# A change to a kernel

A Trainium2 kernel in Tile for eight cores. Each change is traced through the code before it is run; then its result is given, and at the end why.

## The inputs

From the reference program:

~~~python
kernel_name = 'mk_seq_preln_d2_jaxref_r8_9247a7'
~~~

The reference program's inputs, by name, type and shape, before any split over the cores:

~~~text
L0_attn_x: bfloat16 [16, 512, 128]
L0_attn_Wq: bfloat16 [128, 128]
L0_attn_bq: bfloat16 [128]
L0_attn_Wk: bfloat16 [128, 128]
L0_attn_bk: bfloat16 [128]
L0_attn_Wv: bfloat16 [128, 128]
L0_attn_bv: bfloat16 [128]
L0_attn_Wo: bfloat16 [128, 128]
L0_attn_bo: bfloat16 [128]
L0_ffn_rw1: bfloat16 [128, 512]
L0_ffn_rb1: bfloat16 [512]
L0_ffn_rw2: bfloat16 [512, 8]
L0_ffn_rb2: bfloat16 [8]
L0_ffn_W1: bfloat16 [8, 128, 512]
L0_ffn_b1: bfloat16 [8, 512]
L0_ffn_W2: bfloat16 [8, 512, 128]
L0_ffn_b2: bfloat16 [8, 128]
L1_attn_w_qkv: bfloat16 [128, 3072]
L1_attn_w_out: bfloat16 [1024, 128]
L1_attn_b_out: bfloat16 [128]
L1_attn_logit_scale: bfloat16 [16, 1, 1]
L1_ffn_phi_w: bfloat16 [2048, 128]
L1_ffn_phi_b: bfloat16 [2048]
L1_ffn_expert_w: bfloat16 [64, 128, 128]
L1_ffn_expert_b: bfloat16 [64, 128]
~~~

## The kernel

This version passes the check below. Parts that the changes do not touch are left out, as marked.

~~~python
import numpy as np
import ml_dtypes
from concourse import mybir
import concourse.bass as bass
from concourse.kernels.custom_comms.mesh import tile_mesh_allgather_device, tile_mesh_alltoall_device
BF = mybir.dt.bfloat16
F32 = mybir.dt.float32
HF = mybir.dt.float16
A = mybir.AluOpType
AF = mybir.ActivationFunctionType
AX = mybir.AxisListType
GROUPS = [list(range(8))]
LN2 = float(np.log(2.0))
LIM_A, LIM_L, LIM_S = 39.0, 75.0, 75.0
def input_shard_spec():
    c = ("core_a", "core_b", "hbm")
    return {
        "L0_attn_x": (c, None, None),
        "L1_ffn_expert_w": (c, None, None),
        "L1_ffn_expert_b": (c, None),
    }
def _consts():
    bf = ml_dtypes.bfloat16
    out = {}
    cols = []
    def put(name, a):
        a = np.asarray(a, np.float32)
        out[name] = (sum(x.shape[1] for x in cols), a.shape[1])
        cols.append(a)
    put("ident", np.eye(128))
    sel = np.zeros((128, 4, 4, 32))
# ... lines 32 to 45 left out
    rs = np.zeros((4, 2, 16, 2, 8, 2, 64))
# ... lines 47 to 53 left out
    pos = np.arange(512)
    tab = np.zeros((29, 2, 4, 512), np.float64)
    sel = np.zeros((29, 2, 4, 4, 32))
    for j in range(4):
        for a in range(7):
            sel[7 * j + a, :, :, j, 8 + a] = 1
        for g in range(4):
            for row, w, v in ((0, 1, pos - 63.5), (3, 0, -1.0 * pos)):
                r = slopes[4 * g + j] * np.sqrt(8.0) * v
                for s in range(3):
                    b = r.astype(bf).astype(np.float64)
                    r = r - b
                    tab[7 * j + row + s, w, g] = b
                    tab[7 * j + row + s, 1 - w, g] = 1
            tab[7 * j + 6, 1, g] = 1
    tab[28] = 1
    return out, c, tab.reshape(29, 4096).astype(bf), sel.reshape(29, 1024).astype(bf)
def kernel(tc, ins, outs):
    nc = tc.nc
    out = outs[0]
    idx, cnp, tabn, seln = _consts()
    cdram = nc.inline_tensor(cnp, name="kc_misc")
    tabd = nc.inline_tensor(tabn, name="kc_tab")
    seld = nc.inline_tensor(seln, name="kc_sel")
    V, S, G, T = nc.vector, nc.scalar, nc.gpsimd, nc.tensor
    mm = T.matmul
    with (
        tc.sbuf_pool(name="cst", bufs=1) as cp,
        tc.sbuf_pool(name="wrk", bufs=2) as wp,
        tc.psum_pool(name="ps", bufs=2) as pp,
    ):
        S.preload_act_table_set("natural_log_exp_and_others")
        def st_tile():
            return pp.tile([128, 2, 512], F32, name="st", tag="st", bufs=2)
        def mm_tile(dt=F32, shape=None):
            return pp.tile(shape or [128, 512], dt, name="mmt", tag="mm", bufs=2)
        def yb_tile(shape):
            return pp.tile(shape, F32, name="ybt", tag="yb", bufs=1)
        def acc_tile(dt=F32, shape=None):
            return pp.tile(shape or [128, 512], dt, name="acct", tag="acc", bufs=1)
        wz = cp.tile([128, 512], BF, name="wz")
        V.memset(wz[:], 0.0)
        def warm(n, tile_fn=mm_tile):
            ps = tile_fn(F32, [128, 512])
            with tc.high_priority(-1000000):
                for _ in range(n):
                    mm(ps[:], wz[:, 0:128], wz[:], start=True, stop=True)
        warm(44)
        x = [cp.tile([128, 4, 128], F32, name=f"x{b}") for b in range(2)]
        xin = cp.tile([128, 2, 4, 128], BF, name="xin")
        cst = cp.tile([128, cnp.shape[1]], BF, name="cst")
        wraw = cp.tile([128, 4, 128], BF, name="wraw")
        tab = wp.tile([29, 2, 4, 512], BF, name="tab", tag="e8", bufs=3)
        asel = wp.tile([29, 2, 4, 4, 32], BF, name="asel", tag="hx", bufs=4)
        def ldx(b):
            nc.sync.dma_start(out=xin[:, b], in_=ins["L0_attn_x"][b].rearrange("(p t) d -> p t d", t=4))
        def ldw(eng, i, n):
            eng.dma_start(out=wraw[:, i], in_=ins["L0_attn_" + n][:, :])
        nc1 = idx["rsel"][0]
        phr = wp.tile([128, 16, 128], BF, name="phr", tag="hx", bufs=4)
        ldx(0)
        S.dma_start(out=cst[:, 0:nc1], in_=cdram[:, 0:nc1])
        ldw(nc.sync, 0, "Wq")
        S.dma_start(out=asel[:].rearrange("p w g j d -> p (w g j d)"), in_=seld[:, :])
        ldw(nc.sync, 1, "Wk")
        S.dma_start(out=tab[:].rearrange("p w g f -> p (w g f)"), in_=tabd[:, :])
        ldx(1)
        ldw(nc.sync, 2, "Wv")
        for i, n in enumerate(("bq", "bk")):
            nc.sync.dma_start(out=asel[28:29, i, :, :, 0:8], in_=ins["L0_attn_" + n][:].rearrange("(o g j d) -> o g j d", o=1, g=4, d=8))
        nc.sync.dma_start(out=phr[:], in_=ins["L1_ffn_phi_w"][:, :].rearrange("(c p) d -> p c d", p=128))
        C = {k: cst[:, o:o + n] for k, (o, n) in idx.items()}
        ident = C["ident"]
        ident16 = cp.tile([128, 128], HF, name="ident16")
        V.tensor_copy(ident16[:], ident)
        brow = cp.tile([64, 128], BF, name="brow")
        G.memset(brow[:], 0.0)
        G.dma_start(out=brow[36:52], in_=ins["L1_ffn_phi_b"][:].rearrange("(a b) -> a b", b=128))
        G.dma_start(out=brow[54:55], in_=ins["L0_attn_bv"][:].rearrange("(a b) -> a b", b=128))
        rows = cp.tile([128, 3, 128], BF, name="rows")
        G.memset(rows[:], 0.0)
        ones = cp.tile([128, 128], BF, name="ones")
        G.memset(ones[:], 1.0)
        G.dma_start(out=rows[0:1, 0], in_=ins["L0_attn_bo"][:].rearrange("(a b) -> a b", a=1))
        G.dma_start(out=rows[0:1, 1], in_=ins["L1_attn_b_out"][:].rearrange("(a b) -> a b", a=1))
        G.dma_start(out=rows[0:1, 2, 0:8], in_=ins["L0_ffn_rb2"][:].rearrange("(a b) -> a b", a=1))
        b2r = cp.tile([16, 128], BF, name="b2r")
        G.memset(b2r[:], 0.0)
        G.dma_start(out=b2r[:].rearrange("(e s) d -> e s d", s=2)[:, 0], in_=ins["L0_ffn_b2"][:, :])
        lsb = cp.tile([128, 16], BF, name="lsb")
        G.dma_start(out=lsb[:], in_=ins["L1_attn_logit_scale"][:, :, :].rearrange("h a b -> (a b) h").to_broadcast([128, 16]))
        ebr = cp.tile([8, 128], BF, name="ebr")
        G.dma_start(out=ebr[:], in_=ins["L1_ffn_expert_b"][:, :])
        zd = nc.inline_tensor(np.zeros((1, 4096), ml_dtypes.bfloat16), name="kc_zero")
        W1r = wp.tile([128, 8, 512], BF, name="W1r", tag="e8", bufs=3)
        W1b = wp.tile([128, 8, 512], BF, name="W1b", tag="e8", bufs=3)
        rwr = wp.tile([128, 2, 512], BF, name="rwr", tag="pt", bufs=9)
# ... lines 151 to 159 left out
        rw2 = cp.tile([128, 4, 8], BF, name="rw2")
        nc.sync.dma_start(out=rw2[:], in_=ins["L0_ffn_rw2"][:, :].rearrange("(c p) e -> p c e", p=128))
        rw1 = cp.tile([128, 512], HF, name="rw1")
        W1 = cp.tile([128, 8, 512], HF, name="W1")
        W2 = cp.tile([128, 8, 4, 128], BF, name="W2")
        nc.sync.dma_start(out=W2[:], in_=ins["L0_ffn_W2"][:, :, :].rearrange("e (c p) d -> p e c d", p=128))
        wqkv = cp.tile([128, 3072], BF, name="wqkv")
        nc.sync.dma_start(out=wqkv[:], in_=ins["L1_attn_w_qkv"][:, :])
        wout = cp.tile([128, 8, 128], BF, name="wout")
        nc.sync.dma_start(out=wout[:], in_=ins["L1_attn_w_out"][:, :].rearrange("(c p) d -> p c d", p=128))
        ew = cp.tile([128, 8, 128], BF, name="ew")
        nc.sync.dma_start(out=ew[:], in_=ins["L1_ffn_expert_w"][:, :, :].rearrange("n d h -> d n h"))
        nc.sync.dma_start(out=cst[:, nc1:], in_=cdram[:, nc1:])
        epsT = cp.tile([128, 2], F32, name="epsT")
        V.memset(epsT[:, 0:1], 1e-5)
        V.memset(epsT[:, 1:2], 16.0 * LN2)
        eps, c16 = epsT[:, 0:1], epsT[:, 1:2]
        def layernorm(b, natural, src=None, aug=None, tile_fn=None, eng=None):
            src = x[b] if src is None else src
            st = wp.tile([128, 4, 6], F32, name="bnst", tag="bnst")
            mv = wp.tile([128, 4, 2], F32, name="bnmv", tag="bnmv")
            for t in range(4):
                V.bn_stats(st[:, t], src[:, t])
            for t in range(4):
                V.bn_aggr(mv[:, t], st[:, t])
            rs = wp.tile([128, 2, 4], F32, name="rs", tag="rs")
            S.activation(rs[:, 0], mv[:, :, 1], AF.Ln, bias=eps)
            S.activation(rs[:, 0], rs[:, 0], AF.Exp, scale=-0.5)
            V.scalar_tensor_tensor(rs[:, 1], mv[:, :, 0], -1.0, rs[:, 0], op0=A.mult, op1=A.mult)
            xn = wp.tile([128, 4, 128], HF, name="xn", tag="xn", bufs=2)
            for t in range(4):
                (eng or (V if t < 2 else G)).tensor_scalar(xn[:, t], src[:, t], rs[:, 0, t:t + 1], rs[:, 1, t:t + 1], op0=A.mult, op1=A.add)
            sv = None
            if aug:
                if aug == "keep":
                    sv = wp.tile([128, 4, 1], HF, name="sv", tag="sv")
                    G.tensor_copy(sv[:], xn[:, :, 127:128])
                G.memset(xn[:, :, 127:128], 1.0)
            ps = (tile_fn or mm_tile)(HF, [128, 4, 128])
            for t in range(4):
                T.transpose(ps[:, t], xn[:, t], ident16[:])
            if sv is not None:
                G.tensor_copy(xn[:, :, 127:128], sv[:])
            xnT = wp.tile([128, 512], HF, name="xnT", tag="xnT", bufs=3)
            if natural:
                V.tensor_copy(xnT[:].rearrange("d (p t) -> d t p", t=4), ps[:])
            else:
                V.tensor_copy(xnT[:].rearrange("d (t p) -> d t p", t=4), ps[:])
            return xn, xnT
        ln0 = [layernorm(b, True, xin[:, b], None, acc_tile, V) for b in range(2)]
        for b in range(2):
            G.tensor_copy(x[b][:], xin[:, b])
        wpad = cp.tile([128, 2, 512], BF, name="wpad")
        wT = cp.tile([128, 2, 128], BF, name="wT")
        for i in range(2):
            ps = mm_tile()
            mm(ps[:], wraw[:, i], C["selpad"], start=True, stop=True)
            V.tensor_copy(wpad[:, i], ps[:])
        bcol = cp.tile([128, 64], F32, name="bcol")
        ps = mm_tile(BF, [128, 64])
        T.transpose(ps[:], brow[:], ident[0:64, 0:64])
        V.tensor_copy(bcol[:], ps[:])
        scl = cp.tile([128, 16], F32, name="scl")
        V.tensor_scalar_min(scl[:], lsb[:], float(np.log(100.0)))
        S.activation(scl[:], scl[:], AF.Exp)
        phT = cp.tile([128, 16, 128], HF, name="phT")
        phr16 = wp.tile([128, 16, 128], HF, name="phr16", tag="hx", bufs=4)
        def phi_prep():
            phr16 = wp.tile([128, 16, 128], HF, name="phr16", tag="hx", bufs=4)
            G.tensor_tensor(phr16[:], phr[:], phr[:, :, 127:128].to_broadcast([128, 16, 128]), op=A.subtract)
            G.tensor_copy(phr16[:, :, 127:128], bcol[:, 36:52].rearrange("p (c o) -> p c o", o=1))
            for hf in range(2):
                ps = mm_tile(HF, [128, 8, 128])
                for c in range(8):
                    T.transpose(ps[:, c], phr16[:, hf * 8 + c], ident16[:])
                (S.copy if hf else V.tensor_copy)(phT[:, hf * 8:hf * 8 + 8], ps[:])
        def moe_prep():
            V.tensor_tensor(rw1[:], rwr[:, 0], rwr[:, 1], op=A.subtract)
            for e in range(8):
                V.tensor_tensor(W1[:, e], W1r[:, e], W1b[:, e], op=A.subtract)
        E = [cp.tile([128, 2, 512], BF, name=f"E{i}") for i in range(16)]
        va0 = [cp.tile([128, 4, 16, 9], HF, name=f"va0_{b}") for b in range(2)]
        xsend = cp.tile([128, 8, 256], BF, name="xsend")
        ET = [E[0:8], E[8:16]]
        qk0 = [[E[8 + 4 * b + g][:].bitcast(HF) for g in range(4)] for b in range(2)]
        fl = cp.tile([128, 4], F32, name="fl")
        nrm = yb_tile([128, 2, 2, 16, 4])
        for b in range(2):
            xn, xnT = ln0[b]
            for g in range(4):
                ps = st_tile()
                for i in range(2):
                    mm(ps[:, i], wpad[:, i, g * 128:(g + 1) * 128], xnT[:], start=True, stop=False)
                    mm(ps[:, i], asel[:, i, g].rearrange("p j d -> p (j d)"), tab[:, i, g], start=False, stop=True)
                (S.copy if g % 2 else V.tensor_copy)(qk0[b][g], ps[:])
                sq = wp.tile([128, 2, 512], BF, name="sq", tag="sq", bufs=2)
                if g % 2:
                    V.tensor_tensor(sq[:], qk0[b][g], qk0[b][g], op=A.mult)
                else:
                    S.activation(sq[:], qk0[b][g], AF.Square)
                for i in range(2):
                    for t in range(4):
                        mm(nrm[:, i, b, 4 * g + t], sq[:, i, t * 128:(t + 1) * 128], C["blk8"], start=True, stop=True)
            if b == 0:
                ps = mm_tile(BF, [128, 2, 128])
                for i in range(2):
                    T.transpose(ps[:, i], wraw[:, 2 + i], ident)
                V.tensor_copy(wT[:], ps[:])
            G.memset(va0[b][:, :, :, 8:9], 1.0)
            ps = acc_tile()
            for kb in range(4):
                mm(ps[:, kb * 128:(kb + 1) * 128], xnT[:, kb * 128:(kb + 1) * 128], wT[:, 0], start=True, stop=True)
            V.tensor_copy(va0[b][:, :, :, 0:8], ps[:].rearrange("p (k h d) -> p k h d", k=4, d=8))
        phi_prep()
        moe_prep()
        V.reduce_max(fl[:, 0:2], nrm[:].rearrange("p i b t h -> p i (b t h)"), axis=AX.X)
        V.reduce_max(fl[:, 2:3], scl[:], axis=AX.X)
        sqp = wp.tile([128, 2048], BF, name="sqp", tag="hx", bufs=4)
        fs = cp.tile([128, 2], F32, name="fs")
        S.activation(sqp[:], phr[:].rearrange("p c d -> p (c d)"), AF.Square, accum_out=fs[:, 0:1])
        S.activation(sqp[:, 0:16], bcol[:, 36:52], AF.Square, accum_out=fs[:, 1:2])
        V.tensor_tensor(fl[:, 3:4], fs[:, 0:1], fs[:, 1:2], op=A.add)
        flh = cp.tile([128, 4], BF, name="flh")
        V.tensor_copy(flh[:], fl[:])
        pf = mm_tile(BF, [1, 4, 128])
        for i in range(4):
            T.transpose(pf[:, i], flh[:, i:i + 1], ident)
        fm = cp.tile([1, 4], F32, name="fm")
        V.reduce_max(fm[:], pf[:], axis=AX.X)
# ... lines 289 to 292 left out
        flag = cp.tile([1, 1], mybir.dt.int32, name="flag")
        V.tensor_scalar(flag[:], fm[:, 3:4], 1.0, None, op0=A.is_gt)
        unsafe = nc.values_load(flag[0:1, 0:1], min_val=0, max_val=1)
        def l0_shift(b, g):
            qk = qk0[b][g]
            sh = wp.tile([128, 4, 4, 32], HF, name="sh", tag="sq", bufs=2)
            m = wp.tile([128, 4, 4], F32, name="m0", tag="bnst")
            G.memset(sh[:], 0.0)
            for qb in range(4):
                n = (qb + 1) * 128
                for j in range(4):
# ... lines 304 to 306 left out
                    sb = wp.tile([128, 512], F32, name="sb", tag="hx", bufs=4)
# ... lines 308 to 316 left out
        def l0_attn(b, slow=False):
            va = va0[b]
            ao = wp.tile([128, 4, 128], HF, name="ao0", tag="k1", bufs=5)
            def pv(g, pts):
                acc = acc_tile(F32, [128, 4, 4, 9])
                for j in range(4):
                    pt, s, h = pts[j // 2], j % 2, 4 * g + j
                    for qb in range(4):
                        for kb in range(qb + 1):
                            sl, o = (kb, (qb - kb) * 128) if kb < 3 else (2, 256)
                            mm(acc[:, qb, j], pt[sl][:, s, o:o + 128], va[:, kb, h], start=(kb == 0), stop=(kb == qb))
                rc = wp.tile([128, 4, 4, 1], F32, name="rc0", tag="rc0")
                V.reciprocal(rc[:], acc[:, :, :, 8:9])
                V.tensor_tensor(ao[:, :, g * 32:(g + 1) * 32].rearrange("p q (j d) -> p q j d", d=8), acc[:, :, :, 0:8],
                                rc[:].to_broadcast([128, 4, 4, 8]), op=A.mult)
            prev = None
            for g in range(4):
                qk = qk0[b][g]
                if slow:
                    l0_shift(b, g)
                pts = []
                for j2 in range(2):
                    pt = [wp.tile([128, 2, 512], BF, name="pt0", tag="pt", bufs=9) for _ in range(3)]
                    pts.append(pt)
                    for sl in range(3):
                        st = st_tile()
                        parts = ((sl, 0, 512 - 128 * sl),) if sl < 2 else ((2, 0, 256), (3, 256, 128))
                        w = 512 if sl == 0 else 384
                        for kb, o, n in parts:
                            for s in range(2):
                                r = 32 * (2 * j2 + s)
                                mm(st[:, s, o:o + n], qk[r:r + 16, 1, kb * 128:kb * 128 + 128], qk[r:r + 16, 0, kb * 128:512],
                                   start=True, stop=True, tile_position=(r, 0))
                        src = st
                        if slow:
                            src = wp.tile([128, 2, 512], F32, name="sc0", tag="hx", bufs=4)
                            V.tensor_scalar_min(src[:, :, 0:w], st[:, :, 0:w], 200.0)
                        S.activation(pt[sl][:, :, 0:w], src[:, :, 0:w], AF.Exp, scale=float(1 / np.sqrt(8.0)))
                        if sl < 2:
                            v, pat = pt[sl][:, :, 0:128], [[0, 2], [1, 128]]
                        else:
                            v, pat = pt[sl][:].rearrange("p s (a k) -> p s a k", k=256)[:, :, :, 0:128], [[0, 2], [0, 2], [1, 128]]
                        G.affine_select(out=v, in_=v, pattern=pat, compare_op=A.is_ge, fill=0.0, base=0, channel_multiplier=-1)
                    if j2 == 0 and prev is not None:
                        pv(g - 1, prev)
                    yield 2.3
                prev = pts
            pv(3, prev)
            ps = acc_tile(HF, [128, 4, 128])
            for qb in range(4):
                T.transpose(ps[:, qb], ao[:, qb], ident16[:])
            aoT = wp.tile([128, 512], HF, name="aoT0", tag="k1", bufs=5)
            V.tensor_scalar(aoT[:], ps[:].rearrange("p a b -> p (a b)"), bcol[:, 54:55], None, op0=A.add)
            ps = acc_tile(F32, [128, 4, 128])
            for t in range(4):
                mm(ps[:, t], ones[:], rows[:, 0], start=True, stop=False)
                mm(ps[:, t], aoT[:].rearrange("e (p t) -> e t p", t=4)[:, t], wT[:, 1], start=False, stop=True)
            V.tensor_tensor(x[b][:], x[b][:], ps[:], op=A.add)
            yield 2
        def moe(b, ract):
            xn, xnT = layernorm(b, False, None, "drop")
            yield 2
            hr = wp.tile([128, 4, 512], HF, name="hr", tag="hx", bufs=4)
            for c in range(4):
                ps = mm_tile()
                mm(ps[:], rw1[:, c * 128:(c + 1) * 128], xnT[:], start=True, stop=True)
                if c % 2:
                    V.tensor_scalar_max(hr[:, c], ps[:], 0.0)
                else:
                    S.activation(hr[:, c], ps[:], AF.Relu)
            yield 2
            ps = mm_tile(F32, [128, 4, 8])
            for t in range(4):
                mm(ps[:, t], ones[:], rows[:, 2, 0:8], start=True, stop=False)
                for c in range(4):
                    mm(ps[:, t], hr[:, c, t * 128:(t + 1) * 128], rw2[:, c], start=False, stop=(c == 3))
            if b == 0:
                warm(16, lambda dt, sh: yb_tile(sh))
            sc = wp.tile([128, 4, 8], F32, name="sc", tag="sc")
            V.tensor_copy(sc[:], ps[:])
            srt = wp.tile([128, 4, 8], F32, name="srt", tag="srt")
            for t in range(4):
                V.max(srt[:, t], sc[:, t])
            e = wp.tile([128, 4, 8], F32, name="ge", tag="ge")
            V.tensor_tensor(e[:], sc[:], srt[:, :, 0:1].to_broadcast([128, 4, 8]), op=A.subtract)
            S.activation(e[:], e[:], AF.Exp)
            mk = wp.tile([128, 4, 8], F32, name="gm", tag="gm")
            V.tensor_tensor(mk[:], sc[:], srt[:, :, 1:2].to_broadcast([128, 4, 8]), op=A.is_ge)
            V.tensor_tensor(e[:], e[:], mk[:], op=A.mult)
            sm = wp.tile([128, 4, 1], F32, name="gs", tag="gs")
            V.reduce_sum(sm[:].rearrange("p a b -> p (a b)"), e[:], axis=AX.X)
            V.reciprocal(sm[:], sm[:])
            gate = wp.tile([128, 4, 8], F32, name="gate", tag="gate")
            V.tensor_tensor(gate[:], e[:], sm[:].to_broadcast([128, 4, 8]), op=A.mult)
            gb = wp.tile([128, 4, 8, 2], HF, name="gb", tag="gb")
            V.tensor_copy(gb[:], gate[:].rearrange("p t (e o) -> p t e o", o=1).to_broadcast([128, 4, 8, 2]))
            ps = mm_tile(HF, [16, 4, 128])
            for t in range(4):
                T.transpose(ps[:, t], gb[:, t].rearrange("p e s -> p (e s)"), ident16[:])
            gT = wp.tile([16, 4, 128], HF, name="gT", tag="gT")
            V.tensor_copy(gT[:], ps[:])
            yield 2
            y = yb_tile([128, 4, 128])
            prev = None
            def second(ex, h):
                for t in range(4):
                    if ex == 0:
                        mm(y[:, t], gT[:, t], b2r[:], start=(t == 0), stop=False, skip_group_check=True)
                    for c in range(4):
                        mm(y[:, t], h[:, c, t * 128:(t + 1) * 128], W2[:, ex, c], start=False, stop=(ex == 7 and c == 3), skip_group_check=True)
            for ex in range(8):
                h = wp.tile([128, 4, 512], HF, name="hx", tag="hx", bufs=4)
                ps = mm_tile()
                mm(ps[:], C["rsel"][0:16, ex * 128:(ex + 1) * 128], gT[:].rearrange("e t p -> e (t p)"), start=True, stop=True)
                xg = wp.tile([128, 512], HF, name="xg", tag="xg", bufs=2)
                V.tensor_tensor(xg[:], xnT[:], ps[:], op=A.mult)
                for c in range(4):
                    ps = mm_tile()
                    mm(ps[:], W1[:, ex, c * 128:(c + 1) * 128], xg[:], start=True, stop=True)
                    if c not in ract[ex]:
                        V.tensor_scalar_max(h[:, c], ps[:], 0.0)
                    else:
                        S.activation(h[:, c], ps[:], AF.Relu)
                if prev is not None:
                    second(*prev)
                prev = (ex, h)
                yield 2.5
            second(*prev)
            V.tensor_tensor(x[b][:], x[b][:], y[:], op=A.add)
            yield 1
        def pair(wide):
            if wide:
                st = st_tile()
                return [st[:, 0], st[:, 1]], [(st, slice(0, 2))]
            p = [mm_tile(F32, [128, 1, 512]) for _ in range(2)]
            return [p[0][:, 0], p[1][:, 0]], [(p[0], slice(0, 1)), (p[1], slice(1, 2))]
        def l1_pre(b, res, wide):
            xn, xnT = layernorm(b, False, tile_fn=acc_tile if wide else None)
            yield 3
            va = [wp.tile([128, 16, 65], HF, name="va1", tag="va1", bufs=8) for _ in range(4)]
            qk = [ET[b][i][:].bitcast(HF) for i in range(8)]
            res += [va, qk]
            ss = (acc_tile(F32, [128, 2, 8, 8]) if wide else yb_tile([128, 2, 8, 8]))
            for i in range(8):
                ps, parts = pair(wide)
                for w in range(2):
                    mm(ps[w], wqkv[:, w * 1024 + i * 128:w * 1024 + i * 128 + 128], xnT[:], start=True, stop=True)
                sq = wp.tile([128, 2, 512], BF, name="sq", tag="sq", bufs=2)
                for p, w in parts:
                    if i % 2 == 0:
                        V.tensor_copy(qk[i][:, w], p[:])
                        S.activation(sq[:, w], p[:], AF.Square)
                    else:
                        S.copy(qk[i][:, w], p[:])
                if i % 2:
# ... lines 472 to 484 left out
            rn = wp.tile([128, 2, 8, 8], F32, name="rn", tag="rn")
# ... lines 486 to 490 left out
            r4 = wp.tile([128, 4, 2, 32], BF, name="r4", tag="r4")
# ... lines 492 to 499 left out
            rT = wp.tile([64, 512], BF, name="rT", tag="rT")
            V.tensor_copy(rT[:], ps[:].rearrange("p a b -> p (a b)"))
            yield 3
            for i in range(8):
# ... lines 504 to 507 left out
                    mm(ps[w], C["rsel"][r:r + 32, o:o + 128], rT[r:r + 32], start=True, stop=True, tile_position=(r, 0))
                for p, w in parts:
                    if i % 2 == 0:
                        V.tensor_tensor(qk[i][:, w], qk[i][:, w], p[:], op=A.mult)
                    else:
                        sq = wp.tile([128, 2, 512], HF, name="sq", tag="sq", bufs=2)
# ... lines 514 to 516 left out
        def l1_attn(b, res, slow=False):
            va, qk = res
            ao = wp.tile([128, 4, 1024], HF, name="ao1", tag="e8", bufs=3)
            def pv(i, pts):
                for s in range(2):
                    h = 2 * i + s
                    acc = acc_tile(F32, [128, 4, 65])
                    for qb in range(4):
                        for kb in range(4):
                            mm(acc[:, qb], pts[kb][:, s, qb * 128:(qb + 1) * 128], va[kb][:, h], start=(kb == 0), stop=(kb == 3))
                    rc = wp.tile([128, 4, 1], F32, name="rc1", tag="rc1")
                    V.reciprocal(rc[:], acc[:, :, 64:65])
                    V.tensor_tensor(ao[:, :, h * 64:(h + 1) * 64], acc[:, :, 0:64], rc[:].to_broadcast([128, 4, 64]), op=A.mult)
            prev = None
            for i in range(8):
                pts = []
                if slow:
                    mrow = wp.tile([1, 2, 512], HF, name="mrow", tag="sq", bufs=2)
                    for s in range(2):
                        r = 64 * s
                        m = wp.tile([128, 4], F32, name="m1", tag="bnst")
                        for qb in range(4):
                            ps = mm_tile()
                            mm(ps[:], qk[i][r:r + 64, 0, qb * 128:(qb + 1) * 128], qk[i][r:r + 64, 1], start=True, stop=True, tile_position=(r, 0))
                            V.reduce_max(m[:, qb:qb + 1], ps[:], axis=AX.X)
                        mh = wp.tile([128, 4], HF, name="m1h", tag="bnmv")
                        V.tensor_scalar_mul(mh[:], m[:], -1.0)
                        ps = mm_tile(HF, [1, 4, 128])
                        for qb in range(4):
                            T.transpose(ps[:, qb], mh[:, qb:qb + 1], ident16[:])
                        V.tensor_copy(mrow[:, s], ps[:].rearrange("p a b -> p (a b)"))
                for kb in range(4):
                    st = st_tile()
                    for s in range(2):
                        r = 64 * s
                        mm(st[:, s], qk[i][r:r + 64, 1, kb * 128:(kb + 1) * 128], qk[i][r:r + 64, 0], start=True, stop=not slow, tile_position=(r, 0))
                    if slow:
                        for s in range(2):
                            mm(st[:, s], ones[0:1], mrow[:, s], start=False, stop=True)
                    pt = wp.tile([128, 2, 512], BF, name="pt1", tag="pt", bufs=9)
                    S.activation(pt[:], st[:], AF.Exp)
                    pts.append(pt)
                if prev is not None:
                    pv(*prev)
                prev = (i, pts)
                yield 3.7
            pv(*prev)
            po = acc_tile(F32, [128, 4, 128])
            for t in range(4):
                ps = mm_tile(HF, [128, 8, 128])
                for c in range(8):
                    T.transpose(ps[:, c], ao[:, t, c * 128:(c + 1) * 128], ident16[:])
                aoT = wp.tile([128, 8, 128], HF, name="aoT1", tag="aoT1")
                S.copy(aoT[:], ps[:])
                mm(po[:, t], ones[:], rows[:, 1], start=True, stop=False)
                for c in range(8):
                    mm(po[:, t], aoT[:, c], wout[:, c], start=False, stop=(c == 7))
            V.tensor_tensor(x[b][:], x[b][:], po[:], op=A.add)
            yield 5
        xt32 = []
        def slow_logits(xnT, t, k):
            ps = mm_tile()
            mm(ps[:], xnT[:, t * 128:(t + 1) * 128], phT[:, 4 * k:4 * k + 4].rearrange("p c s -> p (c s)"), start=True, stop=True)
            return ps[:].rearrange("p (n q) -> p n q", q=32)
        def soft(b, slow=False):
            ETs = ET[b]
            xn, xnT = layernorm(b, False, None, "keep")
            if b == 0:
                xt32.append(wp.tile([128, 16, 128], F32, name="xt32", tag="e8", bufs=3))
            yield 3
            if slow:
                mC = wp.tile([128, 4, 32], F32, name="mC", tag="rC")
                for t in range(4):
                    for k in range(4):
                        mk = wp.tile([128, 32], F32, name="mk", tag="bnst")
                        V.reduce_max((mk if k else mC[:, t])[:], slow_logits(xnT, t, k).rearrange("p n q -> p q n"), axis=AX.X)
                        if k:
                            V.tensor_tensor(mC[:, t], mC[:, t], mk[:], op=A.max)
                mCh = wp.tile([128, 4, 4, 32], HF, name="mCh", tag="k1", bufs=5)
# ... lines 596 to 599 left out
                mCT = wp.tile([128, 512], HF, name="mCT", tag="k1", bufs=5)
                V.tensor_copy(mCT[:], ps[:].rearrange("p a b -> p (a b)"))
            for k in range(4):
                for c2 in range(2):
# ... lines 604 to 608 left out
                    if slow:
                        src = wp.tile([128, 2, 512], F32, name="le", tag="hx", bufs=4)
# ... lines 611 to 614 left out
                D = wp.tile([128, 4, 512], BF, name="D", tag="hx", bufs=4)
                if slow:
                    for t in range(4):
                        L = slow_logits(xnT, t, k)
                        md = wp.tile([128, 2, 16, 1], F32, name="md", tag="rD")
                        V.reduce_max(md[:, 0].rearrange("p n o -> p (n o)"), L, axis=AX.X)
                        sb = wp.tile([128, 16, 32], F32, name="sbd", tag="hx", bufs=4)
# ... lines 622 to 626 left out
                else:
                    SD = mm_tile(F32, [128, 4, 16])
# ... lines 629 to 631 left out
                    rD = wp.tile([128, 4, 16], F32, name="rD", tag="rD")
# ... lines 633 to 650 left out
        def soft_c(b):
            et = ET[b]
            SC = mm_tile(F32, [128, 4, 32])
            for t in range(4):
                for c in range(16):
                    mm(SC[:, t], et[c // 2][:, c % 2, t * 128:(t + 1) * 128], C["sel32"], start=(c == 0), stop=(c == 15))
            rC = wp.tile([128, 4, 32], F32, name="rC", tag="rC")
            V.reciprocal(rC[:], SC[:])
            rCh = wp.tile([128, 4, 4, 32], BF, name="rCh", tag="k1", bufs=5)
            V.tensor_copy(rCh[:], rC[:].rearrange("p t (o q) -> p t o q", o=1).to_broadcast([128, 4, 4, 32]))
            ps = mm_tile(BF, [128, 4, 128])
            for t in range(4):
                T.transpose(ps[:, t], rCh[:, t].rearrange("p a b -> p (a b)"), ident)
            rcb = wp.tile([128, 1, 512], BF, name="rcb", tag="k1", bufs=5)
            V.tensor_copy(rcb[:, 0], ps[:].rearrange("p a b -> p (a b)"))
            yield 2
            for q in range(8):
                V.tensor_tensor(et[q][:], et[q][:], rcb[:].to_broadcast([128, 2, 512]), op=A.mult)
            yield 5
        def fast():
            xt32.clear()
            res = [[], []]
            half, quarter = (1, 3), (3,)
            streams = [
                [("A0", l0_attn(0), ()), ("A1", l0_attn(1), ()), ("P0", l1_pre(0, res[0], True), ("M0",)),
                 ("L0", l1_attn(0, res[0]), ()), ("L1", l1_attn(1, res[1]), ("P1",))],
                [("M0", moe(0, [quarter] * 8), ("A0",)), ("M1", moe(1, [half] * 8), ("A1",)), ("P1", l1_pre(1, res[1], False), ()),
                 ("S0", soft(0), ("L0",)), ("C0", soft_c(0), ()), ("S1", soft(1), ("L1",))],
            ]
            clock, done = [0.0, 0.0], set()
            while any(streams):
                ready = [i for i in range(2) if streams[i] and set(streams[i][0][2]) <= done]
                i = min(ready, key=lambda k: clock[k])
                name, gen, _ = streams[i][0]
                if len(ready) == 1 and streams[1 - i]:
                    clock[1 - i] = max(clock[1 - i], clock[i])
                try:
                    clock[i] += next(gen)
                except StopIteration:
                    done.add(name)
                    streams[i].pop(0)
        def slow():
            xt32.clear()
            for b in range(2):
                r = []
                for st in (l0_attn(b, True), moe(b, [(3,)] * 8), l1_pre(b, r, True), l1_attn(b, r, True), soft(b, True)):
                    for _ in st:
                        pass
            for _ in soft_c(0):
                pass
        with tc.If(unsafe == 0) as cond:
            fast()
        with cond.Else():
            slow()
        recv = wp.tile([128, 8, 256], BF, name="recv", tag="hx", bufs=4)
        tile_mesh_alltoall_device(tc, recv[:], xsend[:], "R P S F -> S P R F", replica_groups=GROUPS)
        for _ in soft_c(1):
            pass
        ps = mm_tile(F32, [128, 2, 128])
        for r in range(8):
            mm(ps[:].rearrange("p a b -> p (a b)"), ident, recv[:, r], start=(r == 0), stop=(r == 7))
        xt = cp.tile([128, 2, 128], F32, name="xt")
        V.tensor_scalar(xt[:], ps[:], -33000.0, 65000.0, op0=A.max, op1=A.min)
        st = cp.tile([128, 2, 6], F32, name="xst")
        mv = cp.tile([128, 2, 2], F32, name="xmv")
# ... lines 716 to 719 left out
        rs = cp.tile([128, 2], F32, name="xrs")
# ... lines 721 to 727 left out
        xh = cp.tile([128, 2, 128], BF, name="xh")
        V.tensor_scalar(xh[:], xt[:], -2.0, 1.0, op0=A.mult, op1=A.add)
        ps = mm_tile(BF, [128, 2, 128])
        for c in range(2):
            T.transpose(ps[:, c], xh[:, c], ident)
        xhT = cp.tile([128, 256], BF, name="xhT")
        V.tensor_copy(xhT[:], ps[:].rearrange("p a b -> p (a b)"))
        ymine = cp.tile([128, 2, 128], BF, name="ymine")
        for c in range(2):
# ... lines 737 to 742 left out
            yb = cp.tile([128, 128], F32, name=f"yb{c}")
            V.tensor_copy(yb[:], pe[:])
            V.tensor_tensor(ymine[:, c], ps[:], yb[:], op=A.add)
        yall = wp.tile([128, 8, 256], BF, name="yall", tag="hx", bufs=4)
        tile_mesh_allgather_device(tc, yall[:], ymine[:].rearrange("p a b -> p (a b)"), "R P F -> S P R F", replica_groups=GROUPS)
        omine = cp.tile([128, 2, 512], BF, name="omine")
        for b in range(2):
# ... lines 750 to 755 left out
            oall = wp.tile([128, 8, 512], BF, name="oall", tag="e8", bufs=3)
# ... lines 757 to 760 left out
~~~

## The check

Each version is built for the chip and then run in the instruction-level simulator with its race detector on. The run must end, and the outputs must be finite and agree with the reference within bounds. A version can fail by a data race, a semaphore race, a deadlock, NaN or inf, wrong values, a read of memory that it has not written, or a refusal by the build. The simulator fills memory that was never written with NaN and refuses most reads of bytes that still belong to an earlier tile. Tile gives a tile its slot at its first write; tiles of one tag take their slots in the order in which the code first writes them, while other ready work may be reordered; a deadlock over slots is found when the kernel is built.

## Change 1, to the kernel above

~~~diff
--- before.py
+++ after.py
@@ -67,7 +67,8 @@
                     tab[7 * j + row + s, 1 - w, g] = 1
             tab[7 * j + 6, 1, g] = 1
     tab[28] = 1
-    return out, c, tab.reshape(29, 4096).astype(bf), sel.reshape(29, 1024).astype(bf)
+    sel = np.concatenate([sel, np.zeros((99,) + sel.shape[1:])])
+    return out, c, tab.reshape(29, 4096).astype(bf), sel.reshape(128, 1024).astype(bf)
 def kernel(tc, ins, outs):
     nc = tc.nc
     out = outs[0]
@@ -103,8 +104,8 @@
         xin = cp.tile([128, 2, 4, 128], BF, name="xin")
         cst = cp.tile([128, cnp.shape[1]], BF, name="cst")
         wraw = cp.tile([128, 4, 128], BF, name="wraw")
-        tab = wp.tile([29, 2, 4, 512], BF, name="tab", tag="e8", bufs=3)
-        asel = wp.tile([29, 2, 4, 4, 32], BF, name="asel", tag="hx", bufs=4)
+        tab = wp.tile([128, 2, 4, 512], BF, name="tab", tag="e8", bufs=3)
+        asel = wp.tile([128, 2, 4, 4, 32], BF, name="asel", tag="hx", bufs=4)
         def ldx(b):
             nc.sync.dma_start(out=xin[:, b], in_=ins["L0_attn_x"][b].rearrange("(p t) d -> p t d", t=4))
         def ldw(eng, i, n):
@@ -116,7 +117,8 @@
         ldw(nc.sync, 0, "Wq")
         S.dma_start(out=asel[:].rearrange("p w g j d -> p (w g j d)"), in_=seld[:, :])
         ldw(nc.sync, 1, "Wk")
-        S.dma_start(out=tab[:].rearrange("p w g f -> p (w g f)"), in_=tabd[:, :])
+        V.memset(tab[:], 0.0)
+        S.dma_start(out=tab[0:29].rearrange("p w g f -> p (w g f)"), in_=tabd[:, :])
         ldx(1)
         ldw(nc.sync, 2, "Wv")
         for i, n in enumerate(("bq", "bk")):
@@ -125,7 +127,6 @@
         C = {k: cst[:, o:o + n] for k, (o, n) in idx.items()}
         ident = C["ident"]
         ident16 = cp.tile([128, 128], HF, name="ident16")
-        V.tensor_copy(ident16[:], ident)
         brow = cp.tile([64, 128], BF, name="brow")
         G.memset(brow[:], 0.0)
         G.dma_start(out=brow[36:52], in_=ins["L1_ffn_phi_b"][:].rearrange("(a b) -> a b", b=128))
@@ -174,21 +175,26 @@
         V.memset(epsT[:, 0:1], 1e-5)
         V.memset(epsT[:, 1:2], 16.0 * LN2)
         eps, c16 = epsT[:, 0:1], epsT[:, 1:2]
-        def layernorm(b, natural, src=None, aug=None, tile_fn=None, eng=None):
-            src = x[b] if src is None else src
+        def ln_stats(src):
             st = wp.tile([128, 4, 6], F32, name="bnst", tag="bnst")
             mv = wp.tile([128, 4, 2], F32, name="bnmv", tag="bnmv")
             for t in range(4):
                 V.bn_stats(st[:, t], src[:, t])
             for t in range(4):
                 V.bn_aggr(mv[:, t], st[:, t])
+            return mv
+        def ln_rs(mv):
             rs = wp.tile([128, 2, 4], F32, name="rs", tag="rs")
             S.activation(rs[:, 0], mv[:, :, 1], AF.Ln, bias=eps)
             S.activation(rs[:, 0], rs[:, 0], AF.Exp, scale=-0.5)
             V.scalar_tensor_tensor(rs[:, 1], mv[:, :, 0], -1.0, rs[:, 0], op0=A.mult, op1=A.mult)
+            return rs
+        def layernorm(b, aug=None, tile_fn=None):
+            src = x[b]
+            rs = ln_rs(ln_stats(src))
             xn = wp.tile([128, 4, 128], HF, name="xn", tag="xn", bufs=2)
             for t in range(4):
-                (eng or (V if t < 2 else G)).tensor_scalar(xn[:, t], src[:, t], rs[:, 0, t:t + 1], rs[:, 1, t:t + 1], op0=A.mult, op1=A.add)
+                (V if t < 3 else G).tensor_scalar(xn[:, t], src[:, t], rs[:, 0, t:t + 1], rs[:, 1, t:t + 1], op0=A.mult, op1=A.add)
             sv = None
             if aug:
                 if aug == "keep":
@@ -201,27 +207,32 @@
             if sv is not None:
                 G.tensor_copy(xn[:, :, 127:128], sv[:])
             xnT = wp.tile([128, 512], HF, name="xnT", tag="xnT", bufs=3)
-            if natural:
+            V.tensor_copy(xnT[:].rearrange("d (t p) -> d t p", t=4), ps[:])
+            return xn, xnT
+        wpad = cp.tile([128, 2, 512], BF, name="wpad")
+        wT = cp.tile([128, 2, 128], BF, name="wT")
+        ln0, rs0 = [], []
+        with tc.manual_schedule(engines={nc.vector.engine, nc.scalar.engine}):
+            st0 = [ln_stats(xin[:, b]) for b in range(2)]
+            V.tensor_copy(ident16[:], ident)
+            for b in range(2):
+                rs0.append(ln_rs(st0[b]))
+                xn = wp.tile([128, 4, 128], HF, name="xn", tag="xn", bufs=2)
+                for t in range(4):
+                    V.tensor_scalar(xn[:, t], xin[:, b, t], rs0[b][:, 0, t:t + 1], rs0[b][:, 1, t:t + 1], op0=A.mult, op1=A.add)
+                if b == 0:
+                    for i in range(2):
+                        ps = mm_tile()
+                        mm(ps[:], wraw[:, i], C["selpad"], start=True, stop=True)
+                        V.tensor_copy(wpad[:, i], ps[:])
+                ps = acc_tile(HF, [128, 4, 128])
+                for t in range(4):
+                    T.transpose(ps[:, t], xn[:, t], ident16[:])
+                xnT = wp.tile([128, 512], HF, name="xnT", tag="xnT", bufs=3)
                 V.tensor_copy(xnT[:].rearrange("d (p t) -> d t p", t=4), ps[:])
-            else:
-                V.tensor_copy(xnT[:].rearrange("d (t p) -> d t p", t=4), ps[:])
-            return xn, xnT
-        ln0 = [layernorm(b, True, xin[:, b], None, acc_tile, V) for b in range(2)]
+                ln0.append((xn, xnT))
         for b in range(2):
             G.tensor_copy(x[b][:], xin[:, b])
-        wpad = cp.tile([128, 2, 512], BF, name="wpad")
-        wT = cp.tile([128, 2, 128], BF, name="wT")
-        for i in range(2):
-            ps = mm_tile()
-            mm(ps[:], wraw[:, i], C["selpad"], start=True, stop=True)
-            V.tensor_copy(wpad[:, i], ps[:])
-        bcol = cp.tile([128, 64], F32, name="bcol")
-        ps = mm_tile(BF, [128, 64])
-        T.transpose(ps[:], brow[:], ident[0:64, 0:64])
-        V.tensor_copy(bcol[:], ps[:])
-        scl = cp.tile([128, 16], F32, name="scl")
-        V.tensor_scalar_min(scl[:], lsb[:], float(np.log(100.0)))
-        S.activation(scl[:], scl[:], AF.Exp)
         phT = cp.tile([128, 16, 128], HF, name="phT")
         phr16 = wp.tile([128, 16, 128], HF, name="phr16", tag="hx", bufs=4)
         def phi_prep():
@@ -250,6 +261,7 @@
                 ps = st_tile()
                 for i in range(2):
                     mm(ps[:, i], wpad[:, i, g * 128:(g + 1) * 128], xnT[:], start=True, stop=False)
+                for i in range(2):
                     mm(ps[:, i], asel[:, i, g].rearrange("p j d -> p (j d)"), tab[:, i, g], start=False, stop=True)
                 (S.copy if g % 2 else V.tensor_copy)(qk0[b][g], ps[:])
                 sq = wp.tile([128, 2, 512], BF, name="sq", tag="sq", bufs=2)
@@ -270,6 +282,13 @@
             for kb in range(4):
                 mm(ps[:, kb * 128:(kb + 1) * 128], xnT[:, kb * 128:(kb + 1) * 128], wT[:, 0], start=True, stop=True)
             V.tensor_copy(va0[b][:, :, :, 0:8], ps[:].rearrange("p (k h d) -> p k h d", k=4, d=8))
+        bcol = cp.tile([128, 64], F32, name="bcol")
+        ps = mm_tile(BF, [128, 64])
+        T.transpose(ps[:], brow[:], ident[0:64, 0:64])
+        V.tensor_copy(bcol[:], ps[:])
+        scl = cp.tile([128, 16], F32, name="scl")
+        V.tensor_scalar_min(scl[:], lsb[:], float(np.log(100.0)))
+        S.activation(scl[:], scl[:], AF.Exp)
         phi_prep()
         moe_prep()
         V.reduce_max(fl[:, 0:2], nrm[:].rearrange("p i b t h -> p i (b t h)"), axis=AX.X)
@@ -330,6 +349,7 @@
                 V.tensor_tensor(ao[:, :, g * 32:(g + 1) * 32].rearrange("p q (j d) -> p q j d", d=8), acc[:, :, :, 0:8],
                                 rc[:].to_broadcast([128, 4, 4, 8]), op=A.mult)
             prev = None
+            fill = None if slow else yb_tile([128, 512])
             for g in range(4):
                 qk = qk0[b][g]
                 if slow:
@@ -357,6 +377,10 @@
                         else:
                             v, pat = pt[sl][:].rearrange("p s (a k) -> p s a k", k=256)[:, :, :, 0:128], [[0, 2], [0, 2], [1, 128]]
                         G.affine_select(out=v, in_=v, pattern=pat, compare_op=A.is_ge, fill=0.0, base=0, channel_multiplier=-1)
+                        if fill is not None and (b == 0 or g < 2):
+                            with tc.high_priority(-200):
+                                for _ in range(2):
+                                    mm(fill[:], wz[:, 0:128], pt[sl][:, 0], start=True, stop=True)
                     if j2 == 0 and prev is not None:
                         pv(g - 1, prev)
                     yield 2.3
@@ -373,25 +397,24 @@
                 mm(ps[:, t], aoT[:].rearrange("e (p t) -> e t p", t=4)[:, t], wT[:, 1], start=False, stop=True)
             V.tensor_tensor(x[b][:], x[b][:], ps[:], op=A.add)
             yield 2
-        def moe(b, ract):
-            xn, xnT = layernorm(b, False, None, "drop")
+        route = [None, None]
+        def router(b, tf):
+            xn, xnT = layernorm(b, "drop", tf)
             yield 2
             hr = wp.tile([128, 4, 512], HF, name="hr", tag="hx", bufs=4)
             for c in range(4):
-                ps = mm_tile()
+                ps = tf()
                 mm(ps[:], rw1[:, c * 128:(c + 1) * 128], xnT[:], start=True, stop=True)
                 if c % 2:
                     V.tensor_scalar_max(hr[:, c], ps[:], 0.0)
                 else:
                     S.activation(hr[:, c], ps[:], AF.Relu)
             yield 2
-            ps = mm_tile(F32, [128, 4, 8])
+            ps = tf(F32, [128, 4, 8])
             for t in range(4):
                 mm(ps[:, t], ones[:], rows[:, 2, 0:8], start=True, stop=False)
                 for c in range(4):
                     mm(ps[:, t], hr[:, c, t * 128:(t + 1) * 128], rw2[:, c], start=False, stop=(c == 3))
-            if b == 0:
-                warm(16, lambda dt, sh: yb_tile(sh))
             sc = wp.tile([128, 4, 8], F32, name="sc", tag="sc")
             V.tensor_copy(sc[:], ps[:])
             srt = wp.tile([128, 4, 8], F32, name="srt", tag="srt")
@@ -410,12 +433,15 @@
             V.tensor_tensor(gate[:], e[:], sm[:].to_broadcast([128, 4, 8]), op=A.mult)
             gb = wp.tile([128, 4, 8, 2], HF, name="gb", tag="gb")
             V.tensor_copy(gb[:], gate[:].rearrange("p t (e o) -> p t e o", o=1).to_broadcast([128, 4, 8, 2]))
-            ps = mm_tile(HF, [16, 4, 128])
+            ps = tf(HF, [16, 4, 128])
             for t in range(4):
                 T.transpose(ps[:, t], gb[:, t].rearrange("p e s -> p (e s)"), ident16[:])
             gT = wp.tile([16, 4, 128], HF, name="gT", tag="gT")
             V.tensor_copy(gT[:], ps[:])
             yield 2
+            route[b] = (xnT, gT)
+        def moe(b, ract):
+            xnT, gT = route[b]
             y = yb_tile([128, 4, 128])
             prev = None
             def second(ex, h):
@@ -424,12 +450,18 @@
                         mm(y[:, t], gT[:, t], b2r[:], start=(t == 0), stop=False, skip_group_check=True)
                     for c in range(4):
                         mm(y[:, t], h[:, c, t * 128:(t + 1) * 128], W2[:, ex, c], start=False, stop=(ex == 7 and c == 3), skip_group_check=True)
+            def gated(ex):
+                ps = mm_tile()
+                mm(ps[:], C["rsel"][0:16, ex * 128:(ex + 1) * 128], gT[:].rearrange("e t p -> e (t p)"), start=True, stop=True)
+                xg = wp.tile([128, 512], HF, name="xg", tag="xg", bufs=3)
+                V.tensor_tensor(xg[:], xnT[:], ps[:], op=A.mult)
+                return xg
+            xgs = [gated(0)]
             for ex in range(8):
                 h = wp.tile([128, 4, 512], HF, name="hx", tag="hx", bufs=4)
-                ps = mm_tile()
-                mm(ps[:], C["rsel"][0:16, ex * 128:(ex + 1) * 128], gT[:].rearrange("e t p -> e (t p)"), start=True, stop=True)
-                xg = wp.tile([128, 512], HF, name="xg", tag="xg", bufs=2)
-                V.tensor_tensor(xg[:], xnT[:], ps[:], op=A.mult)
+                if ex < 7:
+                    xgs.append(gated(ex + 1))
+                xg = xgs[ex]
                 for c in range(4):
                     ps = mm_tile()
                     mm(ps[:], W1[:, ex, c * 128:(c + 1) * 128], xg[:], start=True, stop=True)
@@ -451,7 +483,7 @@
             p = [mm_tile(F32, [128, 1, 512]) for _ in range(2)]
             return [p[0][:, 0], p[1][:, 0]], [(p[0], slice(0, 1)), (p[1], slice(1, 2))]
         def l1_pre(b, res, wide):
-            xn, xnT = layernorm(b, False, tile_fn=acc_tile if wide else None)
+            xn, xnT = layernorm(b, tile_fn=acc_tile if wide else None)
             yield 3
             va = [wp.tile([128, 16, 65], HF, name="va1", tag="va1", bufs=8) for _ in range(4)]
             qk = [ET[b][i][:].bitcast(HF) for i in range(8)]
@@ -580,7 +612,7 @@
             return ps[:].rearrange("p (n q) -> p n q", q=32)
         def soft(b, slow=False):
             ETs = ET[b]
-            xn, xnT = layernorm(b, False, None, "keep")
+            xn, xnT = layernorm(b, "keep")
             if b == 0:
                 xt32.append(wp.tile([128, 16, 128], F32, name="xt32", tag="e8", bufs=3))
             yield 3
@@ -672,9 +704,10 @@
             res = [[], []]
             half, quarter = (1, 3), (3,)
             streams = [
-                [("A0", l0_attn(0), ()), ("A1", l0_attn(1), ()), ("P0", l1_pre(0, res[0], True), ("M0",)),
+                [("A0", l0_attn(0), ()), ("A1", l0_attn(1), ()), ("R1", router(1, acc_tile), ()), ("P0", l1_pre(0, res[0], True), ("M0",)),
                  ("L0", l1_attn(0, res[0]), ()), ("L1", l1_attn(1, res[1]), ("P1",))],
-                [("M0", moe(0, [quarter] * 8), ("A0",)), ("M1", moe(1, [half] * 8), ("A1",)), ("P1", l1_pre(1, res[1], False), ()),
+                [("R0", router(0, mm_tile), ("A0",)), ("M0", moe(0, [quarter] * 4 + [half] * 4), ()), ("M1", moe(1, [half] * 8), ("R1",)),
+                 ("P1", l1_pre(1, res[1], False), ()),
                  ("S0", soft(0), ("L0",)), ("C0", soft_c(0), ()), ("S1", soft(1), ("L1",))],
             ]
             clock, done = [0.0, 0.0], set()
@@ -693,7 +726,7 @@
             xt32.clear()
             for b in range(2):
                 r = []
-                for st in (l0_attn(b, True), moe(b, [(3,)] * 8), l1_pre(b, r, True), l1_attn(b, r, True), soft(b, True)):
+                for st in (l0_attn(b, True), router(b, mm_tile), moe(b, [(3,)] * 8), l1_pre(b, r, True), l1_attn(b, r, True), soft(b, True)):
                     for _ in st:
                         pass
             for _ in soft_c(0):
~~~

### Trace

1. Hunks in order.
- `_consts`: `sel` grows from 29 to 128 rows and is returned as (128, 1024).
- `tab` (tag `e8`) and `asel` (tag `hx`) become 128 partitions. `tab` gets `V.memset`, then a DMA into `[0:29]`.
- The `ident16` copy moves.
- `layernorm` is split into `ln_stats`, `ln_rs` and the rest. The first two norms run in a `manual_schedule` block with `wpad`.
- The `bcol` and `scl` code moves below the QK loop.
- The `asel`/`tab` matmuls get their own `i` loop (tag `st`).
- `l0_attn` gains `fill` (tag `yb`, one buffer) and filler matmuls reading `pt[sl][:, 0]`.
- `moe` is split into `router` and `moe`. `xg` goes to 3 buffers and `gated` runs one expert ahead.
- `soft`, `l1_pre`, the streams and `slow` follow the new signatures.

2. Shapes of the position tables. `np.zeros((99,) + sel.shape[1:])` added to 29 rows gives 128, and 2·4·4·32 = 1024 columns, equal to `asel`. The DMA writes all 128 rows of `asel`, and the `bq`/`bk` loads still write row 28. In `tab`, rows 29 to 127 come from the memset and rows 0 to 28 from the later DMA on the same tile, which Tile orders as a write after a write. The added contraction rows are 0·0, so the sum is unchanged. `_consts` is partly left out, but the return lines shown fix the shapes.

3. Can the manual block stall? Vector order: two stats, `ident16`, `rs`, four `xn`, two `wpad` copies, `xnT`, then b = 1. Tags `bnst`, `bnmv`, `rs` and `xn` hold two each, and at most two of each are live. The `acc` tile of b = 0 is freed by `V.tensor_copy(xnT...)`, which precedes the write of the second `acc` tile. `mm` has two buffers for the warm tile and two `wpad` tiles, and each is evacuated by a copy that waits only on a matmul whose inputs are DMAs. Scalar order is Ln, Exp, Ln, Exp, each fed by statistics emitted earlier. No cycle.

4. Is `bcol` read before its new place? Its readers are `phi_prep()`, called after the move, then the `fs` square and `l0_attn`. The printed QK loop uses neither `bcol` nor `scl`. The order is sound.

5. Accumulation groups in `st`: `ps[:, 0]` and `ps[:, 1]` are 512 fp32 each, so one bank each. Opening both groups before closing either is harmless, because a `first_mm` clears only its own bank (the Trainium skill, PSUM page).

6. Router and moe. `tf` is `mm_tile` or `acc_tile`; both accept `(dt, shape)`. R1 on the single `acc` buffer copies out each tile before writing the next, and A1, the previous user, lies ahead of it in the stream. `gT` has two buffers for b = 0 and b = 1. For `xnT` with three, R1's is the fourth and takes a slot of a finished `ln0` tile; P0's is the fifth and takes the other. `hx` holds `hr`, the previous `h` and the current `h`: three of four. `xg` holds two of three. `route[1]` is set before M1 because M1 requires R1.

7. The `yb` bank: `nrm` (read before the branch), `fill` of A0, `fill` of A1, then `y` of M0. Is `y` first written before A1's last filler? A0 costs 8·2.3 + 2 = 20.4, and clock 1 is lifted to 20.4.
- A1 step 1 → 22.7; R0 → 22.4, then 24.4.
- A1 step 2 → 25.0; R0 → 26.4.
- A1 step 3 → 27.3; R0 ends; M0 ex 0 → 28.9, with no `second` yet.
- A1 step 4 (g = 1, j2 = 1, the last filler under `g < 2`) → 29.6.
- M0 ex 1 calls `second(0, ...)`, the first write of `y`.

So `y` follows the last filler in code order. The margin is small, but there is no cycle. Banks: 4 (`st`) + 2 + 1 + 1 = 8, unchanged.

8. Filler operands: `mm(fill[:], wz[:, 0:128], pt[sl][:, 0], start=True, stop=True)`. The output is 512 fp32, one bank; `wz` is fully zeroed. The moving operand is `pt[sl][:, 0]`, all 512 columns. Are they all written?

9. The writer is `S.activation(pt[sl][:, :, 0:w], ...)` with `w = 512 if sl == 0 else 384`.
- sl = 0: columns 0 to 511 are written, and the filler reads 0 to 511.
- sl = 1: columns 0 to 383 are written; `affine_select` rewrites 0 to 127. Columns 384 to 511 are not written.
- sl = 2: columns 0 to 383 are written; the select with `k=256` touches 0 to 127 and 256 to 383. Columns 384 to 511 are again unwritten.

The older reader, `pv`, takes `o:o + 128` with o at most (3 − 1)·128 = 256 for kb = 1 and at most 256 for sl = 2, so it ends at 384. Thus nothing needed that tail before; the filler is its first reader.

10. What lies in the tail? Tag `pt` has nine slots. `rwr` is the one earlier user in the printed lines, and 151 to 159 are left out. In A0, g = 0, j2 = 0, the sl = 1 tile has either a fresh slot, whose last 128 columns are NaN fill, or a slot whose tail still belongs to an earlier tile. Either way the bytes are not this tile's. The zeros in `wz` give no cover, since the operand is still read and 0·NaN is NaN. `fill` is never read, so no output would carry it; the offence is the read itself.

11. Is that code reached? `fill` is set when `slow` is false, and `b == 0` admits every g. `fast()` runs when `unsafe == 0`, the ordinary case for drawn inputs. Low priority only delays these matmuls, since no later instruction writes the tail of that tile.

12. SBUF growth is one `xg` buffer of 1 KiB; the total cannot be formed, as the widths in `cst` are left out.

13. Weighing: the slots, banks and renamed values close. The filler on sl = 1 reads 128 columns that the tile never received, on every schedule, at the first head group. The forecast is a refused read of unwritten or stale bytes; a NaN report from the same matmul is the lesser alternative.

Verdict before the run: it reads memory that it has not written, or goes out of bounds (chance of passing: 6 in 100).

### Result

The version read memory that it had not written, or went out of bounds.

~~~text
concourse.bass_interp.WorkerFailure: Worker process crashed during simulation: 1 (exit code 1), 2 (exit code 1), 3 (exit code 1), 4 (exit code 1), 5 (exit code 1), 6 (exit code 1), 7 (exit code 1), 8 (exit code 1)
Worker 1 raised RuntimeError: Attempt to read data for sbuf tensor pt0_532 (id: 84) accessed memory that's partially uninitialized
(The other workers' errors are in this exception's `raised`, and on stderr.)
~~~

## Trying a fix

Steps 8 to 10 already found this fault. The message's `pt0_532` is a `pt0` tile of tag `pt`, called partially uninitialized: for `sl` 1 and 2 the activation stops at `w = 384`, while the filler reads all 512 columns of `pt[sl][:, 0]`. The filler has to stop at `w`.

~~~diff
--- before.py
+++ after.py
@@ -381,5 +381,5 @@
                             with tc.high_priority(-200):
                                 for _ in range(2):
-                                    mm(fill[:], wz[:, 0:128], pt[sl][:, 0], start=True, stop=True)
+                                    mm(fill[:, 0:w], wz[:, 0:128], pt[sl][:, 0, 0:w], start=True, stop=True)
                     if j2 == 0 and prev is not None:
                         pv(g - 1, prev)
~~~

With `0:w` on both operands, the filler reads only columns that the activation of the same tile wrote, 512 for `sl` 0 and 384 otherwise, and still fits one bank. No space is added. The remaining risk is a second fault hidden behind the early stop. The traces of steps 2 to 7 closed, so a pass is more likely than not. Chance of passing: 83 in 100.

The patched version passed the check.

The pass confirms that bounding the filler to `w` removes the refused read, and that no second fault of the kernel shows in this check; the patched version was not run on a chip. The patch cures the fault and adds no order. It gives up 128 columns of each filler matmul for `sl` 1 and 2. The printed code shows no other place to mend, since `warm` reads the fully zeroed `wz`. No run tested the other hunks alone.

## Why change 1 failed

The deciding rule is the check's own: a plain matmul's read of memory that was never written is refused, even when its result is discarded. Before the change `pv` and `affine_select` were the readers of these tiles, and both stayed within the written columns.

On a chip the harm is nil by the code: no instruction reads `fill`, and the next user of the `yb` tag, `y`, begins with `start=(t == 0)`. By the Trainium skill's PSUM page, that clears the bank's written-bits, so its matmuls overwrite what the filler left.

The trace in hindsight. Step 9 decided it, and step 10 placed the offence in the read itself rather than in an output. The counts recompute: `pv` ends at 384 for `sl` 1 and 2, the banks sum to 8, and in step 7 the last filler is traced at 29.6, before `second(0, ...)`. One clause of step 3 is false: the warm tile is not evacuated by a copy, since no instruction reads it, and its slot is free once its matmuls end. The conclusion of that step does not change. The patched version keeps the manual block, the moved `bcol`, the `router` split and the `yb` order, and it passes, so the doubts of steps 3, 4, 6 and 7 are settled for the check. Step 11 assumed that the fast arm runs, since part of the flag computation is left out; the message is consistent with it. Step 12 left the space total open because of unseen widths; the build of the patched version accepted it.

To carry over. When a change adds dummy matmuls that read existing tiles, compare the columns each one reads with the columns the tile's writer fills for every loop index, even if the result is discarded and the other operand is zero.
